# A change to a kernel

A Trainium2 kernel in raw Bass. Each change is traced through the code before it is run; then its result is given, and at the end why.

## The inputs

From the reference program:

~~~python
kernel_name = 'mk_macaron_d1_jaxref_r8_023bc1'
_drawn_inputs = setup_inputs
def setup_inputs(seed: int=0):
    np.random.seed(seed)
    _w = jnp.asarray
    def _L0_attn_setup():
        import jax, jax.numpy as jnp
        import numpy as np
        KEY_DIM = 16
        key = jax.random.key(seed)
        k1, k2, k3, k4, k5 = jax.random.split(key, 5)
        B, N, D, H, KD, VD = (2, 256, 128, 16, 16, 64)
        return {'x': jax.random.normal(k1, (B, N, D), dtype=jnp.float32), 'query_proj': jax.random.normal(k2, (H, KD, D), dtype=jnp.float32) * 0.02, 'key_proj': jax.random.normal(k3, (H, KD, D), dtype=jnp.float32) * 0.02, 'value_proj': jax.random.normal(k4, (H, VD, D), dtype=jnp.float32) * 0.02, 'output_proj': jax.random.normal(k5, (D, H, VD), dtype=jnp.float32) * 0.02}
    _L0_attn_in = _L0_attn_setup()
    def _L0_ffn_setup():
        import jax, jax.numpy as jnp
        import numpy as np
        NS, L, H = (8, 256, 128)
        M, E, K = (512, 8, 2)
        EPS = 1e-09
        key = jax.random.key(seed)
        ks = jax.random.split(key, 5)
        s = 0.02
        return {'x': jax.random.normal(ks[0], (NS, L, H), jnp.float32), 'Wr': jax.random.normal(ks[1], (H, E), jnp.float32) * s, 'br': jnp.zeros((E,), jnp.float32), 'W1': jax.random.normal(ks[2], (E, H, M), jnp.float32) * s, 'b1': jnp.zeros((E, M), jnp.float32), 'W2': jax.random.normal(ks[3], (E, M, H), jnp.float32) * s, 'b2': jnp.zeros((E, H), jnp.float32)}
    _L0_ffn_in = _L0_ffn_setup()
    _d = {'L0_attn_x': _L0_attn_in['x'], 'L0_attn_query_proj': _L0_attn_in['query_proj'], 'L0_attn_key_proj': _L0_attn_in['key_proj'], 'L0_attn_value_proj': _L0_attn_in['value_proj'], 'L0_attn_output_proj': _L0_attn_in['output_proj'], 'L0_ffn_Wr': _L0_ffn_in['Wr'], 'L0_ffn_br': _L0_ffn_in['br'], 'L0_ffn_W1': _L0_ffn_in['W1'], 'L0_ffn_b1': _L0_ffn_in['b1'], 'L0_ffn_W2': _L0_ffn_in['W2'], 'L0_ffn_b2': _L0_ffn_in['b2']}
    _x0 = _d['L0_attn_x']
    _d['L0_attn_x'] = jax.random.normal(jax.random.fold_in(jax.random.key(seed), 1), (2, 1024, 128), dtype=_x0.dtype)
    del _x0
    return _d
def setup_inputs(seed=0):
    import zlib
    import numpy as np
    out = dict(_drawn_inputs(seed))
    spreads = {'L0_ffn_br': (0.0, 0.1), 'L0_ffn_b1': (0.0, 0.469), 'L0_ffn_b2': (0.0, 0.1)}
    factors = {'L0_attn_query_proj': 8.0,
     'L0_attn_key_proj': 8.0,
     'L0_attn_value_proj': 8.0,
     'L0_attn_output_proj': 8.0}
    for name, (base, spread) in spreads.items():
        noise = np.random.default_rng([zlib.crc32(name.encode()), seed]).standard_normal(out[name].shape)
        drawn = base * np.exp(spread * noise) if base else spread * noise
        out[name] = jnp.asarray(drawn.astype(out[name].dtype))
    for name, factor in factors.items():
        out[name] = (out[name] * factor).astype(out[name].dtype)
    return out
~~~

## The kernel

This version passes the check below.

~~~python
import concourse.bass as bass
from concourse import mybir
from contextlib import ExitStack
F32 = mybir.dt.float32
F32R = mybir.dt.float32r
ALU = mybir.AluOpType
ACT = mybir.ActivationFunctionType
AX = mybir.AxisListType
P = 128
D = 128
B, N = 2, 1024
TOK = B * N
NT = TOK // P
GR = TOK // 512
TPG = NT // GR
E, M = 8, 512
MC = M // P
H, KD, VD = 16, 16, 64
MT = N // P
NP = H // 2
PAIRS = B * NP
STEPS = PAIRS * MT
ERING, VRING, SLOTS = 8, 4, 3
LEAD = 5
LN_EPS = 1e-5
EPS = 1e-9
SCALE = float(KD) ** -0.5
C_ID, C_PRI = 0, P
C_W = P + E
def macaron_kernel(nc, x, cst, wqk, wv, wo, wr, br, w1, b1, w2, b2, out):
    ctx = ExitStack()
    with ctx:
        def sem(name):
            return ctx.enter_context(nc.semaphore(name))
        def sb(name, shape, dt, stack=ctx):
            return stack.enter_context(nc.sbuf_tensor(name, shape, dt))
        ps = ctx.enter_context(nc.psum_tensor("ps", [P, 8 * 512], F32))
        def bank(b, n=1):
            return ps[:, b * 512:(b + n) * 512]
        xt = sb("xt", [P, NT, D], F32)
        xhi = sb("xhi", [P, TOK], F32R)
        xlo = sb("xlo", [P, TOK], F32R)
        xn = sb("xn", [P, 2, TPG, D], F32)
        consts = sb("consts", [P, C_W], F32)
        ident = consts[:, C_ID:C_ID + P]
        priority = consts[:, C_PRI:C_PRI + E]
        stats = sb("stats", [P, NT, 6], F32)
        mv = sb("mv", [P, NT, 2], F32)
        rstd = sb("rstd", [P, NT], F32)
        mark = sb("mark", [P, 8], F32)
        mhalf = sb("mhalf", [P, TPG], F32)
        wr_sb = sb("wr_sb", [P, E], F32)
        br_sb = sb("br_sb", [P, E], F32)
        b1_sb = sb("b1_sb", [P, 2, MC], F32)
        b2_sb = sb("b2_sb", [P, E], F32)
        w1raw = sb("w1raw", [P, 2, M], F32)
        w2raw = sb("w2raw", [P, 2, MC * D], F32)
        w1hi = sb("w1hi", [P, 2, M], F32R)
        w1lo = sb("w1lo", [P, 2, M], F32R)
        w2hi = sb("w2hi", [P, 2, MC * D], F32R)
        w2lo = sb("w2lo", [P, 2, MC * D], F32R)
        ffn = ExitStack()
        gb = sb("gb", [P, 2, TOK], F32, ffn)
        hf = sb("hf", [P, MC, 512], F32, ffn)
        hhi = sb("hhi", [P, 2, MC, 512], F32R, ffn)
        xf = sb("xf", [P, TOK], F32, ffn)
        hlo = sb("hlo", [P, 2, MC, 512], F32R, ffn)
        ysc = sb("ysc", [P, 2, 512], F32, ffn)
        pr = sb("pr", [P, NT, E], F32, ffn)
        gw = sb("gw", [P, NT, E], F32, ffn)
        pick = sb("pick", [P, 2, NT, E], F32, ffn)
        rest = sb("rest", [P, NT, E], F32, ffn)
        rcol = sb("rcol", [P, NT], F32, ffn)
        col = sb("col", [P, NT], F32, ffn)
        gte = sb("gte", [P, E, NT], F32, ffn)
        gT = sb("gT", [P, P], F32, ffn)
        acc = sb("acc", [P, TOK], F32, ffn)
        ffn.close()
        att = ExitStack()
        oT1 = ExitStack()
        oT_b1 = sb("oT_b1", [P, NP, N], F32, oT1)
        oT1.close()
        V = sb("V", [P, NT, H * VD], F32, att)
        oT_b0 = sb("oT_b0", [P, NP, N], F32, att)
        oT = (oT_b0, oT_b1)
        qs = sb("qs", [P, 2, N], F32R, att)
        ks = sb("ks", [P, 2, N], F32R, att)
        wo_sb = sb("wo_sb", [P, NP, D], F32, att)
        vs = sb("vs", [P, VRING, 2 * VD], F32, att)
        nmax = sb("nmax", [P, ERING], F32, att)
        esum = sb("esum", [P, ERING], F32, att)
        rsum = sb("rsum", [P, 2 * VRING], F32, att)
        early = ExitStack()
        sthi = sb("sthi", [P, 4, 512], F32R, early)
        stlo = sb("stlo", [P, 4, 512], F32R, early)
        wqkraw = sb("wqkraw", [P, 4 * P], F32, early)
        wqkhi = sb("wqkhi", [P, 4 * P], F32R, early)
        wqklo = sb("wqklo", [P, 4 * P], F32R, early)
        wvraw = sb("wvraw", [P, H * VD], F32, early)
        wvhi = sb("wvhi", [P, H * VD], F32R, early)
        wvlo = sb("wvlo", [P, H * VD], F32R, early)
        early.close()
        ef = sb("ef", [P, ERING, N], F32, att)
        att.close()
        qkd = nc.dram_tensor("qk_parts", [2, H, 2, KD, TOK], F32, kind="Internal").ap()
        gd = [nc.dram_tensor(f"gates{f}", [P, P], F32, kind="Internal").ap() for f in range(2)]
        x_v = x.rearrange("b n d -> (b n) d").rearrange("(g t p) d -> g p t d", g=GR, p=P)
        out_v = out.rearrange("b n d -> (b n) d").rearrange("(g t p) d -> g p t d", g=GR, p=P)
        s_x = [sem(f"s_x{g}") for g in range(GR)]
        s_cst = sem("s_cst")
        s_fill = sem("s_fill")
        s_out = sem("s_out")
        class Norm:
            def __init__(self, k, src):
                self.k, self.src = k, src
                self.back = sem(f"n{k}_back")
                self.res = sem(f"n{k}_res")
                self.st = sem(f"n{k}_st")
                self.mv = sem(f"n{k}_mv")
                self.eps = sem(f"n{k}_eps")
                self.rstd = sem(f"n{k}_rstd")
                self.xn = sem(f"n{k}_xn")
                self.fwd = sem(f"n{k}_fwd")
                self.x32 = sem(f"n{k}_x32")
                self.hi = sem(f"n{k}_hi")
                self.lo = sem(f"n{k}_lo")
        norms = [Norm(0, None), Norm(1, acc), Norm(2, None), Norm(3, acc)]
        def back_bank(n, g):
            return g if n.k == 2 else (4, 5, 0, 1)[g]
        def back_pe(pe, n, g):
            for t in range(TPG):
                at = (g * TPG + t) * P
                last = nc.tensor.transpose(bank(back_bank(n, g))[:, t * P:(t + 1) * P], n.src[:, at:at + P], ident)
            last.then_inc(n.back, 1)
        def residual_dve(dve, n, g):
            dve.wait_ge(n.back, g - 1 if n.k == 2 else g + 1)
            xg = xt[:, g * TPG:(g + 1) * TPG, :]
            nc.vector.tensor_tensor(xg, xg, bank(back_bank(n, g)).rearrange("p (t d) -> p t d", d=D),
                                    ALU.add).then_inc(n.res, 1)
        def forward_pe(pe, n, g):
            pe.wait_ge(n.xn, g + 1)
            if g >= 2:
                pe.wait_ge(n.lo, g - 1)
            for t in range(TPG):
                last = nc.tensor.transpose(bank(6 + g % 2)[:, t * P:(t + 1) * P], xn[:, g % 2, t, :], ident)
            last.then_inc(n.fwd, 1)
        def norm_pe(pe, n, F):
            for g in range(GR + 1):
                if g < GR:
                    forward_pe(pe, n, g)
                if g > 0:
                    logits_pe(pe, F, g - 1)
        def high_act(act, n, g):
            cols = slice(g * 512, (g + 1) * 512)
            act.wait_ge(n.fwd, g + 1)
            if n.k != 1:
                nc.scalar.activation(xf[:, cols], bank(6 + g % 2), ACT.Copy).then_inc(n.x32, 1)
            nc.scalar.activation(xhi[:, cols], bank(6 + g % 2), ACT.Copy).then_inc(n.hi, 1)
        def norm_act(act, n):
            for g in range(GR):
                high_act(act, n, g)
        def norm_pool(pool, n):
            for g in range(GR):
                r = rstd[:, g * TPG:(g + 1) * TPG]
                pool.wait_ge(n.mv, g + 1)
                nc.gpsimd.tensor_scalar(r, mv[:, g * TPG:(g + 1) * TPG, 1], LN_EPS, None, ALU.add).then_inc(n.eps, 1)
                pool.wait_ge(n.eps, g + 1)
                nc.gpsimd.tensor_tensor(r, r, mhalf[:, :], ALU.pow).then_inc(n.rstd, 1)
        def statistics_dve(dve, n, g):
            if n.k == 0:
                dve.wait_ge(s_x[g], 16)
            elif n.k == 2 and g < 2:
                dve.wait_ge(s_res, TPG * (g + 1))
            else:
                residual_dve(dve, n, g)
                dve.wait_ge(n.res, g - 1 if n.k == 2 else g + 1)
            for t in range(g * TPG, (g + 1) * TPG):
                last = nc.vector.bn_stats(stats[:, t, :], xt[:, t, :])
            last.then_inc(n.st, 1)
            dve.wait_ge(n.st, g + 1)
            for t in range(g * TPG, (g + 1) * TPG):
                last = nc.vector.bn_aggr(mv[:, t, :], stats[:, t, :])
            last.then_inc(n.mv, 1)
        def scaled_dve(dve, n, g):
            dve.wait_ge(n.rstd, g + 1)
            if g >= 2:
                dve.wait_ge(n.fwd, g - 1)
            for t in range(TPG):
                a = g * TPG + t
                last = nc.vector.tensor_scalar(xn[:, g % 2, t, :], xt[:, a, :], mv[:, a, 0:1], rstd[:, a:a + 1],
                                               ALU.subtract, ALU.mult)
            last.then_inc(n.xn, 1)
        def low_dve(dve, n, g):
            cols = slice(g * 512, (g + 1) * 512)
            dve.wait_ge(n.hi, g + 1)
            nc.vector.tensor_tensor(xlo[:, cols], bank(6 + g % 2), xhi[:, cols].bitcast(F32),
                                    ALU.subtract).then_inc(n.lo, 1)
        def norm_dve(dve, n):
            done = 2 if n.k == 2 else 0
            for g in range(done, GR + 2):
                if g < GR:
                    statistics_dve(dve, n, g)
                if done <= g - 1 < GR:
                    scaled_dve(dve, n, g - 1)
                if g >= 2:
                    low_dve(dve, n, g - 2)
        class Ffn:
            def __init__(self, f, n, after):
                self.f, self.n, self.after = f, n, after
                self.logit = sem(f"f{f}_logit")
                self.sh = sem(f"f{f}_sh")
                self.ex = sem(f"f{f}_ex")
                self.lg = sem(f"f{f}_lg")
                self.chain = sem(f"f{f}_chain")
                self.g = sem(f"f{f}_g")
                self.gT = sem(f"f{f}_gT")
                self.gTs = sem(f"f{f}_gTs")
                self.gd = sem(f"f{f}_gd")
                self.acc0 = sem(f"f{f}_acc0")
                self.whi = sem(f"f{f}_whi")
                self.wready = sem(f"f{f}_wready")
                self.h = sem(f"f{f}_h")
                self.gelu = sem(f"f{f}_gelu")
                self.hi = sem(f"f{f}_hi")
                self.lo = sem(f"f{f}_lo")
                self.y = sem(f"f{f}_y")
                self.scaled = sem(f"f{f}_scaled")
                self.acc = sem(f"f{f}_acc")
                self.w = [sem(f"f{f}_w{u}") for u in range(2)]
                self.gb = [sem(f"f{f}_gb{u}") for u in range(2)]
                self.b1 = [sem(f"f{f}_b1{u}") for u in range(2)]
        ffns = [Ffn(0, norms[0], norms[1]), Ffn(1, norms[2], norms[3])]
        Y0 = A0 = 2
        S0 = L0 = 4
        SKEW = 3
        def load_expert(q, F, e, u):
            q.dma_start(w1raw[:, u, :], w1[bass.ds(e, 1), :, :].rearrange("a p n -> (a p) n")).then_inc(F.w[u], 16)
            q.dma_start(w2raw[:, u, :], w2[bass.ds(e, 1), :, :].rearrange("a p n -> (a p) n")).then_inc(F.w[u], 16)
        def load_gates(q, F, e, u):
            src = gd[F.f].rearrange("a b -> (a b)").rearrange("(e n) -> e n", e=E)[bass.ds(e, 1), :]
            q.dma_start(gb[:, u, :], src.broadcast_to([P, TOK])).then_inc(F.gb[u], 16)
        def load_bias(q, F, e, u):
            q.dma_start(b1_sb[:, u, :], b1[bass.ds(e, 1), :, :].rearrange("a p n -> (a p) n")).then_inc(F.b1[u], 16)
        def first_weights_sync(sp, F):
            for e in range(2):
                load_expert(sp, F, e, e)
                load_bias(sp, F, e, e)
        def first_weights_act(act, F):
            act.wait_ge(F.w[0], 32)
            high_weights(F, 0)
        def first_weights_pool(pool, F):
            pool.wait_ge(F.whi, 1)
            low_weights(F, 0)
        def high_weights(F, u):
            nc.scalar.activation(w1hi[:, u, :], w1raw[:, u, :], ACT.Copy)
            nc.scalar.activation(w2hi[:, u, :], w2raw[:, u, :], ACT.Copy).then_inc(F.whi, 1)
        def low_weights(F, u):
            nc.gpsimd.tensor_tensor(w1lo[:, u, :], w1raw[:, u, :], w1hi[:, u, :].bitcast(F32), ALU.subtract)
            nc.gpsimd.tensor_tensor(w2lo[:, u, :], w2raw[:, u, :], w2hi[:, u, :].bitcast(F32),
                                    ALU.subtract).then_inc(F.wready, 1)
        def ffn_sync(sp, F):
            sp.wait_ge(F.gTs, 1)
            sp.dma_start(gd[F.f], gT[:, :]).then_inc(F.gd, 16)
            sp.wait_ge(F.gd, 16)
            for e in range(2):
                load_gates(sp, F, e, e)
            with sp.Fori(0, E // 2 - 1) as i:
                for u in range(2):
                    sp.wait_ge(F.wready, i * 2 + (u + 1))
                    load_expert(sp, F, i * 2 + (u + 2), u)
                for u in range(2):
                    sp.wait_ge(F.gelu, i * 32 + 16 * (u + 1))
                    load_bias(sp, F, i * 2 + (u + 2), u)
                    sp.wait_ge(F.scaled, i * 8 + (S0 + 4 * (u + 1)))
                    load_gates(sp, F, i * 2 + (u + 2), u)
        def ffn_units(eng, body):
            body(0, True, False)
            with eng.Fori(1, E // 2 - 1) as i:
                body(i, False, False)
            body(E // 2 - 1, False, True)
        def next_expert(i, s):
            return s % GR == 0 and not (isinstance(i, int) and i == E // 2 - 1 and s >= GR)
        def logits_pe(pe, F, g):
            pe.wait_ge(F.n.x32, g + 1)
            for t in range(g * TPG, (g + 1) * TPG):
                last = nc.tensor.matmul(bank(5)[:, t * E:(t + 1) * E], xf[:, t * P:(t + 1) * P], wr_sb[:, :],
                                        start=True, stop=True)
            last.then_inc(F.logit, 1)
        def ffn_pe(pe, F):
            pe.wait_ge(F.n.lo, GR)
            def hidden(i, s, mc):
                u, tt = (s // GR) % 2, s % GR
                if tt == 0 and mc == 0:
                    pe.wait_ge(F.wready, i * 2 + (s // GR + 1))
                if not (isinstance(i, int) and i == 0 and s == 0):
                    pe.wait_ge(F.gelu, i * 32 + (4 * s + mc - 3))
                w = slice(mc * P, (mc + 1) * P)
                cols = slice(tt * 512, (tt + 1) * 512)
                nc.tensor.matmul(bank(mc), w1lo[:, u, w], xhi[:, cols], start=True, stop=False)
                nc.tensor.matmul(bank(mc), w1hi[:, u, w], xlo[:, cols], start=False, stop=False)
                nc.tensor.matmul(bank(mc), w1hi[:, u, w], xhi[:, cols], start=False, stop=True).then_inc(F.h, 1)
            def output(i, s, mc):
                u, tt = s // GR, s % GR
                if mc == 0:
                    pe.wait_ge(F.scaled, i * 8 + (s + S0 - 3))
                pe.wait_ge(F.lo, i * 32 + (4 * s + mc + 1 + L0))
                w = slice(mc * D, (mc + 1) * D)
                y = bank(4 + s % 4)
                nc.tensor.matmul(y, w2lo[:, u, w], hhi[:, s % 2, mc, :], start=(mc == 0), stop=False)
                nc.tensor.matmul(y, w2hi[:, u, w], hlo[:, s % 2, mc, :], start=False, stop=False)
                last = nc.tensor.matmul(y, w2hi[:, u, w], hhi[:, s % 2, mc, :], start=False, stop=(mc == MC - 1))
                if mc == MC - 1:
                    last.then_inc(F.y, 1)
            for mc in range(MC):
                hidden(0, 0, mc)
            def body(i, first, last):
                for s in range(2 * GR):
                    if first and s == 2:
                        pe.wait_ge(F.g, 1)
                        nc.tensor.transpose(bank(7)[:, 0:P], gte[:, :, :].rearrange("p e t -> p (e t)"),
                                            ident).then_inc(F.gT, 1)
                    for mc in range(MC):
                        if not (last and s == 2 * GR - 1):
                            hidden(i, s + 1, mc)
                        if first and s == 3 and mc == 0:
                            pe.wait_ge(F.gTs, 1)
                        output(i, s, mc)
            ffn_units(pe, body)
            pe.wait_ge(F.gelu, GR * E * MC)
            for g in range(GR):
                pe.wait_ge(F.acc, A0 + GR * (E - 1) + g + 1)
                back_pe(pe, F.after, g)
        def ffn_act(act, F):
            act.wait_ge(F.sh, 1)
            nc.scalar.activation(pr[:, :, :], pr[:, :, :], ACT.Exp).then_inc(F.ex, 1)
            def front(i, s):
                u = s // GR % 2
                if s % GR == 0:
                    act.wait_ge(F.b1[u], i * 16 + (s // (2 * GR) + 1) * 16)
                for mc in range(MC):
                    act.wait_ge(F.h, i * 32 + (4 * s + mc + 1))
                    act.wait_ge(F.lo, i * 32 + (4 * s + mc + 1))
                    nc.scalar.activation(hf[:, mc, :], bank(mc), ACT.Gelu,
                                         bias=b1_sb[:, u, mc:mc + 1]).then_inc(F.gelu, 1)
            def back(i, s):
                if next_expert(i, s):
                    u = (s // GR + 1) % 2
                    e = i * 2 + s // GR
                    act.wait_ge(F.y, e * 4 + Y0)
                    act.wait_ge(F.w[u], (i + (s // GR + 1) // 2) * 32 + 32)
                    high_weights(F, u)
            def body(i, first, last):
                for s in range(2 * GR):
                    if not (last and s == 2 * GR - 1):
                        front(i, s + 1)
                    back(i, s)
            front(0, 0)
            ffn_units(act, body)
        def ffn_pool(pool, F):
            nc.gpsimd.memset(acc[:, :], 0.0).then_inc(F.acc0, 1)
            if F.f == 0:
                first_weights_pool(pool, F)
                att_weights_pool(pool)
            def body(i, first, last):
                for s in range(2 * GR):
                    tt = s % GR
                    pool.wait_ge(F.scaled, i * 8 + (s + 1 + S0))
                    a = acc[:, tt * 512:(tt + 1) * 512]
                    nc.gpsimd.tensor_tensor(a, a, ysc[:, s % 2, :], ALU.add).then_inc(F.acc, 1)
                    if tt == GR - 2 and not last:
                        pool.wait_ge(F.whi, i * 2 + (s // GR + 3))
                        low_weights(F, s // GR)
            pool.wait_ge(F.whi, 2)
            low_weights(F, 1)
            pool.wait_ge(F.acc0, 1)
            ffn_units(pool, body)
        def ffn_dve(dve, F):
            dve.wait_ge(F.logit, GR)
            nc.vector.tensor_tensor(pr[:, :, :], bank(5)[:, 0:NT * E].rearrange("p (t e) -> p t e", e=E),
                                    br_sb[:, :].unsqueeze(1).broadcast_to([P, NT, E]), ALU.add).then_inc(F.lg, 1)
            dve.wait_ge(F.lg, 1)
            nc.vector.tensor_reduce(col[:, :], pr[:, :, :], AX.X, ALU.max).then_inc(F.lg, 1)
            dve.wait_ge(F.lg, 2)
            nc.vector.tensor_tensor(pr[:, :, :], pr[:, :, :], col[:, :].unsqueeze(2).broadcast_to([P, NT, E]),
                                    ALU.subtract).then_inc(F.sh, 1)
            nc.vector.memset(mark[:, 0 + 4 * F.f:1 + 4 * F.f], 0.0).then_inc(F.scaled, S0)
            nc.vector.memset(mark[:, 1 + 4 * F.f:2 + 4 * F.f], 0.0).then_inc(F.acc, A0)
            nc.vector.memset(mark[:, 2 + 4 * F.f:3 + 4 * F.f], 0.0).then_inc(F.y, Y0)
            nc.vector.memset(mark[:, 3 + 4 * F.f:4 + 4 * F.f], 0.0).then_inc(F.lo, L0)
            def router():
                count = [0]
                def link(ins):
                    count[0] += 1
                    ins.then_inc(F.chain, 1)
                def linked():
                    dve.wait_ge(F.chain, count[0])
                def over(t):
                    return t.unsqueeze(2).broadcast_to([P, NT, E])
                dve.wait_ge(F.ex, 1)
                link(nc.vector.tensor_reduce(col[:, :], pr[:, :, :], AX.X, ALU.add))
                yield
                linked()
                link(nc.vector.reciprocal(rcol[:, :], col[:, :]))
                yield
                linked()
                link(nc.vector.tensor_tensor(pr[:, :, :], pr[:, :, :], over(rcol[:, :]), ALU.mult))
                for k in range(2):
                    src = (pr, rest)[k]
                    one = pick[:, k, :, :]
                    yield
                    linked()
                    link(nc.vector.tensor_reduce(col[:, :], src[:, :, :], AX.X, ALU.max))
                    yield
                    linked()
                    link(nc.vector.tensor_tensor(one, src[:, :, :], over(col[:, :]), ALU.is_equal))
                    yield
                    linked()
                    link(nc.vector.tensor_tensor(gw[:, :, :], one, priority.unsqueeze(1).broadcast_to([P, NT, E]),
                                                 ALU.mult))
                    yield
                    linked()
                    link(nc.vector.tensor_reduce(col[:, :], gw[:, :, :], AX.X, ALU.max))
                    yield
                    linked()
                    link(nc.vector.tensor_tensor(one, gw[:, :, :], over(col[:, :]), ALU.is_equal))
                    if k == 0:
                        yield
                        linked()
                        link(nc.vector.scalar_tensor_tensor(rest[:, :, :], one, -2.0, pr[:, :, :], ALU.mult, ALU.add))
                yield
                linked()
                link(nc.vector.tensor_tensor(gw[:, :, :], pick[:, 0, :, :], pick[:, 1, :, :], ALU.add))
                yield
                linked()
                link(nc.vector.tensor_tensor(gw[:, :, :], gw[:, :, :], pr[:, :, :], ALU.mult))
                for last in range(2):
                    yield
                    linked()
                    link(nc.vector.tensor_reduce(col[:, :], gw[:, :, :], AX.X, ALU.add))
                    yield
                    linked()
                    link(nc.vector.tensor_scalar(col[:, :], col[:, :], EPS, None, ALU.add))
                    yield
                    linked()
                    link(nc.vector.reciprocal(rcol[:, :], col[:, :]))
                    yield
                    linked()
                    if not last:
                        link(nc.vector.tensor_tensor(gw[:, :, :], gw[:, :, :], over(rcol[:, :]), ALU.mult))
                nc.vector.scalar_tensor_tensor(gte[:, :, :].rearrange("p e t -> p t e"), gw[:, :, :], 0.5,
                                               over(rcol[:, :]), ALU.mult, ALU.mult).then_inc(F.g, 1)
            def front(i, s, gates=iter(())):
                dve.wait_ge(F.y, i * 8 + (s + Y0 - 1))
                for mc in range(MC):
                    dve.wait_ge(F.gelu, i * 32 + (4 * s + mc + 1))
                    nc.vector.tensor_copy(hhi[:, s % 2, mc, :], hf[:, mc, :]).then_inc(F.hi, 1)
                    next(gates, None)
                    dve.wait_ge(F.hi, i * 32 + (4 * s + mc + 1))
                    nc.vector.tensor_tensor(hlo[:, s % 2, mc, :], hf[:, mc, :], hhi[:, s % 2, mc, :].bitcast(F32),
                                            ALU.subtract).then_inc(F.lo, 1)
                    next(gates, None)
            def back(i, s):
                u, tt = s // GR, s % GR
                if tt == 0:
                    dve.wait_ge(F.gb[u], i * 16 + 16)
                dve.wait_ge(F.y, i * 8 + (s + 1 + Y0))
                dve.wait_ge(F.acc, i * 8 + (s + A0 - 1))
                nc.vector.scalar_tensor_tensor(ysc[:, s % 2, :], bank(4 + s % 4), b2_sb[:, bass.ds(i * 2 + u, 1)],
                                               gb[:, u, tt * 512:(tt + 1) * 512], ALU.add,
                                               ALU.mult).then_inc(F.scaled, 1)
            def body(i, first, last):
                for s in range(2 * GR):
                    if not (last and s + SKEW >= 2 * GR):
                        front(i, s + SKEW)
                    back(i, s)
            gates = router()
            for _ in range(3):
                next(gates)
            for s in range(SKEW):
                front(0, s, gates)
            for _ in gates:
                pass
            dve.wait_ge(F.gT, 1)
            nc.vector.tensor_copy(gT[:, :], bank(7)[:, 0:P]).then_inc(F.gTs, 1)
            ffn_units(dve, body)
        s_wv = sem("s_wv")
        s_wqk = sem("s_wqk")
        s_whi = sem("s_whi")
        s_wlo = sem("s_wlo")
        s_qk = sem("s_qk")
        s_qkhi = sem("s_qkhi")
        s_qklo = sem("s_qklo")
        s_st = [sem(f"s_st{u}") for u in range(4)]
        s_v = sem("s_v")
        s_va = sem("s_va")
        s_wo = sem("s_wo")
        s_pair = [sem(f"s_pair{u}") for u in range(2)]
        s_s = sem("s_s")
        s_max = sem("s_max")
        s_exp = sem("s_exp")
        s_rs = sem("s_rs")
        s_vs = sem("s_vs")
        s_av = [sem(f"s_av{half}") for half in range(2)]
        s_o = [sem(f"s_o{half}") for half in range(2)]
        s_op = sem("s_op")
        s_res = sem("s_res")
        V_BANKS = (4, 5, 0, 1)
        UNITS = [(what, hg, g) for g in range(GR) for what in range(2) for hg in range(2)]
        PAIR_DMAS = 6
        HEADS = 2 * STEPS
        def slot_bank(u):
            return 2 * (u % SLOTS)
        def first_step(k):
            return k * MT
        def last_step(k):
            return k * MT + MT - 1
        def att_weights_sync(sp):
            sp.dma_start(wqkraw[:, :], wqk).then_inc(s_wqk, 16)
            sp.dma_start(wvraw[:, :], wv).then_inc(s_wv, 16)
            sp.dma_start(wo_sb[:, :, :], wo.rearrange("(p hh) v d -> (hh v) p d", hh=2)).then_inc(s_wo, 16)
        def att_weights_act(act):
            act.wait_ge(s_wqk, 16)
            nc.scalar.activation(wqkhi[:, :], wqkraw[:, :], ACT.Copy).then_inc(s_whi, 1)
            act.wait_ge(s_wv, 16)
            nc.scalar.activation(wvhi[:, :], wvraw[:, :], ACT.Copy).then_inc(s_whi, 1)
        def att_weights_pool(pool):
            pool.wait_ge(s_whi, 1)
            nc.gpsimd.tensor_tensor(wqklo[:, :], wqkraw[:, :], wqkhi[:, :].bitcast(F32), ALU.subtract).then_inc(s_wlo, 1)
            pool.wait_ge(s_whi, 2)
            nc.gpsimd.tensor_tensor(wvlo[:, :], wvraw[:, :], wvhi[:, :].bitcast(F32), ALU.subtract).then_inc(s_wlo, 1)
        def att_sync(sp):
            def load_pair(k):
                b, p = divmod(k, NP)
                u = k % 2
                cols = slice(b * N, (b + 1) * N)
                for hh in range(2):
                    for part in range(2):
                        rows = slice(hh * 64 + 2 * part * KD, hh * 64 + 2 * (part + 1) * KD)
                        src = qkd[0, 2 * p + hh:2 * p + hh + 1, part, :, cols].broadcast_to([2, KD, N])
                        sp.dma_start(qs[rows, u, :].bitcast(F32), src).then_inc(s_pair[u], 16)
                    rows = slice(hh * 64, hh * 64 + 64)
                    src = qkd[1, 2 * p + hh, :, :, cols].rearrange("c k n -> (c k) n")
                    src = src.unsqueeze(0).broadcast_to([2, 2 * KD, N])
                    sp.dma_start(ks[rows, u, :].bitcast(F32), src).then_inc(s_pair[u], 16)
            def stage(n):
                what, hg, g = UNITS[n]
                sp.wait_ge(s_qklo, n + 1)
                rows = slice(hg * 8, hg * 8 + 8)
                for part, st in enumerate((sthi, stlo)):
                    dst = qkd[what, rows, part, :, g * 512:(g + 1) * 512]
                    sp.dma_start(dst, st[:, n % 4, :].bitcast(F32)).then_inc(s_st[n % 4], 16)
            early_units = len(UNITS) * 3 // 4
            for n in range(early_units):
                stage(n)
            for u in range(4):
                sp.wait_ge(s_st[u], 32 * len(UNITS) // B // 4)
            load_pair(0)
            for n in range(early_units, len(UNITS)):
                stage(n)
            load_pair(1)
            for u in range(4):
                sp.wait_ge(s_st[u], 32 * len(UNITS) // 4)
            for k in range(2, PAIRS):
                sp.wait_ge(s_s, 2 * first_step(k - 1))
                load_pair(k)
        def att_pe(pe):
            n = norms[1]
            for g in range(2):
                forward_pe(pe, n, g)
            pe.wait_ge(s_wlo, 2)
            def values(unit):
                t, half = divmod(unit, 2)
                if unit == 2:
                    pe.wait_ge(n.res, GR)
                if unit >= 4:
                    pe.wait_ge(s_va, unit - 3)
                w = slice(half * 512, (half + 1) * 512)
                cols = slice(t * P, (t + 1) * P)
                o = bank(V_BANKS[unit % 4])
                nc.tensor.matmul(o, xlo[:, cols], wvhi[:, w], start=True, stop=False)
                nc.tensor.matmul(o, xhi[:, cols], wvlo[:, w], start=False, stop=False)
                nc.tensor.matmul(o, xhi[:, cols], wvhi[:, w], start=False, stop=True).then_inc(s_v, 1)
            for u, (what, hg, g) in enumerate(UNITS):
                if what == 0 and hg == 0:
                    pe.wait_ge(n.lo, g + 1)
                if u >= 2:
                    pe.wait_ge(s_qklo, u - 1)
                cols = slice(g * 512, (g + 1) * 512)
                w = slice((what * 2 + hg) * P, (what * 2 + hg + 1) * P)
                o = bank(2 + u % 2)
                nc.tensor.matmul(o, wqklo[:, w], xhi[:, cols], start=True, stop=False)
                nc.tensor.matmul(o, wqkhi[:, w], xlo[:, cols], start=False, stop=False)
                nc.tensor.matmul(o, wqkhi[:, w], xhi[:, cols], start=False, stop=True).then_inc(s_qk, 1)
                values(u)
                if u % 4 == 1 and g < 2:
                    forward_pe(pe, n, g + 2)
            for unit in range(len(UNITS), 2 * NT):
                values(unit)
            pe.wait_ge(s_va, 2 * NT)
            pe.wait_ge(s_qklo, len(UNITS))
            pe.wait_ge(s_wo, 16)
            def scores(u):
                if u >= HEADS:
                    return
                t, x = divmod(u, 2)
                k, m = divmod(t, MT)
                if m == 0 and x == 0:
                    pe.wait_ge(s_pair[k % 2], 16 * PAIR_DMAS * (k // 2 + 1))
                if u >= SLOTS:
                    pe.wait_ge(s_exp, u - SLOTS + 1)
                rows = slice(x * 64, (x + 1) * 64)
                for half in range(2):
                    last = nc.tensor.matmul(bank(slot_bank(u) + half), ks[rows, k % 2, m * P:(m + 1) * P],
                                            qs[rows, k % 2, half * 512:(half + 1) * 512], start=True, stop=True)
                last.then_inc(s_s, 1)
            def products(t, half):
                k, m = divmod(t, MT)
                pe.wait_ge(s_exp, 2 * t + 2)
                pe.wait_ge(s_vs, t + 1)
                if m == 0 and k > 0:
                    pe.wait_ge(s_o[half], k)
                if half == 1 and m == 0 and k >= NP:
                    pe.wait_ge(s_res, k - NP + 1)
                for x in range(2):
                    last = nc.tensor.matmul(bank(6 + half)[x * VD:(x + 1) * VD, :], vs[:, t % VRING, x * VD:(x + 1) * VD],
                                            ef[:, (2 * t + x) % ERING, half * 512:(half + 1) * 512],
                                            start=(m == 0), stop=(m == MT - 1))
                last.then_inc(s_av[half], 1)
            def outproj(b, j, o):
                for p in range(NP):
                    last = nc.tensor.matmul(o, oT[b][:, p, j * P:(j + 1) * P], wo_sb[:, p, :],
                                            start=(p == 0), stop=(p == NP - 1))
                return last
            for u in range(LEAD):
                scores(u)
            for t in range(STEPS):
                scores(2 * t + LEAD)
                scores(2 * t + LEAD + 1)
                products(t, 0)
                k, m = divmod(t, MT)
                if m == 0 and k >= NP:
                    pe.wait_ge(s_o[0], k)
                    pe.wait_ge(s_o[1], k)
                    outproj(0, k - NP, bank(7)[:, 0:D]).then_inc(s_op, 1)
                products(t, 1)
            for g in range(2, GR):
                pe.wait_ge(s_o[g - 2], PAIRS)
                for tt in range(TPG):
                    last = outproj(1, (g - 2) * TPG + tt, bank(back_bank(norms[2], g))[:, tt * D:(tt + 1) * D])
                last.then_inc(norms[2].back, 1)
        def att_act(act):
            for g in range(2):
                high_act(act, norms[1], g)
            def values(unit):
                t, half = divmod(unit, 2)
                act.wait_ge(s_v, unit + 1)
                nc.scalar.activation(V[:, t, half * 512:(half + 1) * 512], bank(V_BANKS[unit % 4]),
                                     ACT.Copy).then_inc(s_va, 1)
            for n, (what, hg, g) in enumerate(UNITS):
                act.wait_ge(s_qk, n + 1)
                if n >= 4:
                    act.wait_ge(s_st[n % 4], 32 * (n // 4))
                nc.scalar.activation(sthi[:, n % 4, :], bank(2 + n % 2), ACT.Copy,
                                     scale=(SCALE, 1.0)[what]).then_inc(s_qkhi, 1)
                values(n)
                if n % 4 == 1 and g < 2:
                    high_act(act, norms[1], g + 2)
            for unit in range(len(UNITS), 2 * NT):
                values(unit)
            def exps(u):
                c = u % ERING
                act.wait_ge(s_max, u + 1)
                if u >= ERING:
                    act.wait_ge(s_av[1], (u - ERING) // 2 + 1)
                nc.scalar.activation(ef[:, c, :], bank(slot_bank(u), 2), ACT.Exp, bias=nmax[:, c:c + 1],
                                     accum_out=esum[:, c:c + 1]).then_inc(s_exp, 1)
            def second_half(k):
                b, p = divmod(k, NP)
                act.wait_ge(s_av[1], last_step(k) + 1)
                nc.scalar.activation(oT[b][:, p, 512:1024], bank(7), ACT.Copy).then_inc(s_o[1], 1)
            for u in range(4):
                act.wait_ge(s_st[u], 32 * len(UNITS) // 4)
            for u in range(HEADS):
                exps(u)
                for k in range(PAIRS - 1):
                    if u == 2 * last_step(k) + 5:
                        second_half(k)
            second_half(PAIRS - 1)
        def att_dve(dve):
            n = norms[1]
            statistics_dve(dve, n, 0)
            statistics_dve(dve, n, 1)
            scaled_dve(dve, n, 0)
            statistics_dve(dve, n, 2)
            scaled_dve(dve, n, 1)
            low_dve(dve, n, 0)
            statistics_dve(dve, n, 3)
            low_dve(dve, n, 1)
            scaled_dve(dve, n, 2)
            for u, (what, hg, g) in enumerate(UNITS):
                dve.wait_ge(s_qkhi, u + 1)
                nc.vector.scalar_tensor_tensor(stlo[:, u % 4, :], bank(2 + u % 2), (SCALE, 1.0)[what],
                                               sthi[:, u % 4, :].bitcast(F32), ALU.mult,
                                               ALU.subtract).then_inc(s_qklo, 1)
                if u == 1:
                    scaled_dve(dve, n, 3)
                if u % 4 == 2 and g < 2:
                    low_dve(dve, n, g + 2)
            def maxima(u):
                c = u % ERING
                dve.wait_ge(s_s, u + 1)
                nc.vector.tensor_reduce(nmax[:, c:c + 1], bank(slot_bank(u), 2), AX.X, ALU.max,
                                        negate=True).then_inc(s_max, 1)
            def inverses(t):
                c, r = 2 * t % ERING, 2 * (t % VRING)
                dve.wait_ge(s_exp, 2 * t + 2)
                nc.vector.reciprocal(rsum[:, r:r + 2], esum[:, c:c + 2]).then_inc(s_rs, 1)
            def first_half(k):
                b, p = divmod(k, NP)
                dve.wait_ge(s_av[0], last_step(k) + 1)
                nc.vector.tensor_copy(oT[b][:, p, 0:512], bank(6)).then_inc(s_o[0], 1)
            def residual(j):
                dve.wait_ge(s_op, j + 1)
                nc.vector.tensor_tensor(xt[:, j, :], xt[:, j, :], bank(7)[:, 0:D], ALU.add).then_inc(s_res, 1)
            for u in range(HEADS):
                maxima(u)
                if u % 2 == 1 and u >= 3:
                    inverses((u - 3) // 2)
                for k in range(PAIRS - 1):
                    if u == 2 * last_step(k) + 5:
                        first_half(k)
                    if k >= NP - 1 and u == 2 * first_step(k + 1) + 6:
                        residual(k - NP + 1)
            inverses(STEPS - 1)
            for g in range(2):
                statistics_dve(dve, norms[2], g)
            first_half(PAIRS - 1)
            for g in range(2):
                scaled_dve(dve, norms[2], g)
        def att_pool(pool):
            for t in range(STEPS):
                k, m = divmod(t, MT)
                b, p = divmod(k, NP)
                r = 2 * (t % VRING)
                pool.wait_ge(s_rs, t + 1)
                if t >= VRING:
                    pool.wait_ge(s_av[1], t - VRING + 1)
                nc.gpsimd.tensor_tensor(vs[:, t % VRING, :].rearrange("q (h v) -> q h v", h=2),
                                        V[:, b * MT + m, p * 2 * VD:(p + 1) * 2 * VD].rearrange("q (h v) -> q h v", h=2),
                                        rsum[:, r:r + 2].unsqueeze(2).broadcast_to([P, 2, VD]),
                                        ALU.mult).then_inc(s_vs, 1)
        block = ctx.enter_context(nc.Block())
        @block.sync
        def _(sp):
            sp.dma_start(xt[:, 0:TPG, :], x_v[0]).then_inc(s_x[0], 16)
            sp.dma_start(consts[:, :], cst).then_inc(s_cst, 16)
            for g in range(1, GR):
                sp.dma_start(xt[:, g * TPG:(g + 1) * TPG, :], x_v[g]).then_inc(s_x[g], 16)
            sp.dma_start(wr_sb[:, :], wr).then_inc(s_cst, 16)
            sp.dma_start(br_sb[:, :], br.unsqueeze(0).broadcast_to([P, E])).then_inc(s_cst, 16)
            sp.dma_start(b2_sb[:, :], b2).then_inc(s_cst, 16)
            first_weights_sync(sp, ffns[0])
            att_weights_sync(sp)
            ffn_sync(sp, ffns[0])
            att_sync(sp)
            first_weights_sync(sp, ffns[1])
            ffn_sync(sp, ffns[1])
            for g in range(GR):
                sp.wait_ge(norms[3].res, g + 1)
                sp.dma_start(out_v[g], xt[:, g * TPG:(g + 1) * TPG, :]).then_inc(s_out, 16)
            sp.wait_ge(s_out, 16 * GR)
            for F in ffns:
                sp.wait_ge(F.gd, 16)
        @block.gpsimd
        def _(pool):
            nc.gpsimd.memset(mhalf[:, :], -0.5).then_inc(s_fill, 1)
            pool.wait_ge(s_fill, 1)
            norm_pool(pool, norms[0])
            ffn_pool(pool, ffns[0])
            norm_pool(pool, norms[1])
            att_pool(pool)
            first_weights_pool(pool, ffns[1])
            norm_pool(pool, norms[2])
            ffn_pool(pool, ffns[1])
        @block.scalar
        def _(act):
            act.wait_ge(s_cst, 64)
            first_weights_act(act, ffns[0])
            norm_act(act, norms[0])
            att_weights_act(act)
            ffn_act(act, ffns[0])
            att_act(act)
            first_weights_act(act, ffns[1])
            norm_act(act, norms[2])
            ffn_act(act, ffns[1])
        @block.vector
        def _(dve):
            dve.wait_ge(s_cst, 64)
            norm_dve(dve, norms[0])
            ffn_dve(dve, ffns[0])
            att_dve(dve)
            norm_dve(dve, norms[2])
            ffn_dve(dve, ffns[1])
            for g in range(GR):
                residual_dve(dve, norms[3], g)
        @block.tensor
        def _(pe):
            pe.wait_ge(s_cst, 64)
            norm_pe(pe, norms[0], ffns[0])
            ffn_pe(pe, ffns[0])
            att_pe(pe)
            norm_pe(pe, norms[2], ffns[1])
            ffn_pe(pe, ffns[1])
def kernel(L0_attn_x, L0_attn_query_proj, L0_attn_key_proj, L0_attn_value_proj, L0_attn_output_proj,
           L0_ffn_Wr, L0_ffn_br, L0_ffn_W1, L0_ffn_b1, L0_ffn_W2, L0_ffn_b2):
    import numpy as np
    import concourse.bacc as bacc
    from concourse.bass_utils import run_bass_kernel_spmd
    query = np.asarray(L0_attn_query_proj).reshape(KD, H, D).transpose(1, 0, 2)
    key = np.asarray(L0_attn_key_proj)
    consts = np.zeros((P, C_W), np.float32)
    consts[:, C_ID:C_ID + P] = np.eye(P)
    consts[:, C_PRI:] = E - np.arange(E)
    arrays = {
        "x": L0_attn_x,
        "cst": consts,
        "wqk": np.concatenate([query.reshape(H * KD, D), key.reshape(H * KD, D)]).T,
        "wv": np.asarray(L0_attn_value_proj).reshape(H * VD, D).T,
        "wo": np.asarray(L0_attn_output_proj).transpose(1, 2, 0),
        "wr": L0_ffn_Wr,
        "br": L0_ffn_br,
        "w1": L0_ffn_W1,
        "b1": np.asarray(L0_ffn_b1).reshape(E, MC, P).transpose(0, 2, 1),
        "w2": np.asarray(L0_ffn_W2).reshape(E, MC, P, D).transpose(0, 2, 1, 3).reshape(E, P, MC * D),
        "b2": np.asarray(L0_ffn_b2).T,
    }
    nc = bacc.Bacc("TRN2", target_bir_lowering=False, num_devices=1)
    feed, args = {}, []
    for name, a in arrays.items():
        a = np.ascontiguousarray(a)
        feed[f"in_{name}"] = a
        args.append(nc.dram_tensor(f"in_{name}", a.shape, F32, kind="ExternalInput").ap())
    args.append(nc.dram_tensor("out_0", (B, N, D), F32, kind="ExternalOutput").ap())
    macaron_kernel(nc, *args)
    return run_bass_kernel_spmd(nc, [feed], core_ids=[0]).results[0]["out_0"]
~~~

## The check

Each version is built for the chip and then run in the instruction-level simulator with its race detector on. The run must end, and the outputs must be finite and agree with the reference within bounds. A version can fail by a data race, a semaphore race, a deadlock, NaN or inf, wrong values, a read of memory that it has not written, or a refusal by the build. The simulator fills memory that was never written with NaN and refuses most reads of bytes that still belong to an earlier tile.

## Change 1, to the kernel above

~~~diff
--- before.py
+++ after.py
@@ -61,6 +61,7 @@
         w2lo = sb("w2lo", [P, 2, MC * D], F32R)
         ffn = ExitStack()
         gb = sb("gb", [P, 2, TOK], F32, ffn)
+        acc = sb("acc", [P, TOK], F32, ffn)
         hf = sb("hf", [P, MC, 512], F32, ffn)
         hhi = sb("hhi", [P, 2, MC, 512], F32R, ffn)
         xf = sb("xf", [P, TOK], F32, ffn)
@@ -74,13 +75,21 @@
         col = sb("col", [P, NT], F32, ffn)
         gte = sb("gte", [P, E, NT], F32, ffn)
         gT = sb("gT", [P, P], F32, ffn)
-        acc = sb("acc", [P, TOK], F32, ffn)
         ffn.close()
         att = ExitStack()
         oT1 = ExitStack()
         oT_b1 = sb("oT_b1", [P, NP, N], F32, oT1)
         oT1.close()
         V = sb("V", [P, NT, H * VD], F32, att)
+        early = ExitStack()
+        first_oT = sb("first_oT", [P, N], F32, early)
+        sthi = sb("sthi", [P, 4, 512], F32R, early)
+        stlo = sb("stlo", [P, 4, 512], F32R, early)
+        wqkhi = sb("wqkhi", [P, 4 * P], F32R, early)
+        wqklo = sb("wqklo", [P, 4 * P], F32R, early)
+        wvhi = sb("wvhi", [P, H * VD], F32R, early)
+        wvlo = sb("wvlo", [P, H * VD], F32R, early)
+        early.close()
         oT_b0 = sb("oT_b0", [P, NP, N], F32, att)
         oT = (oT_b0, oT_b1)
         qs = sb("qs", [P, 2, N], F32R, att)
@@ -90,16 +99,10 @@
         nmax = sb("nmax", [P, ERING], F32, att)
         esum = sb("esum", [P, ERING], F32, att)
         rsum = sb("rsum", [P, 2 * VRING], F32, att)
-        early = ExitStack()
-        sthi = sb("sthi", [P, 4, 512], F32R, early)
-        stlo = sb("stlo", [P, 4, 512], F32R, early)
-        wqkraw = sb("wqkraw", [P, 4 * P], F32, early)
-        wqkhi = sb("wqkhi", [P, 4 * P], F32R, early)
-        wqklo = sb("wqklo", [P, 4 * P], F32R, early)
-        wvraw = sb("wvraw", [P, H * VD], F32, early)
-        wvhi = sb("wvhi", [P, H * VD], F32R, early)
-        wvlo = sb("wvlo", [P, H * VD], F32R, early)
-        early.close()
+        raw = ExitStack()
+        wqkraw = sb("wqkraw", [P, 4 * P], F32, raw)
+        wvraw = sb("wvraw", [P, H * VD], F32, raw)
+        raw.close()
         ef = sb("ef", [P, ERING, N], F32, att)
         att.close()
         qkd = nc.dram_tensor("qk_parts", [2, H, 2, KD, TOK], F32, kind="Internal").ap()
@@ -549,15 +552,15 @@
                 for part, st in enumerate((sthi, stlo)):
                     dst = qkd[what, rows, part, :, g * 512:(g + 1) * 512]
                     sp.dma_start(dst, st[:, n % 4, :].bitcast(F32)).then_inc(s_st[n % 4], 16)
-            early_units = len(UNITS) * 3 // 4
-            for n in range(early_units):
+            half = len(UNITS) // B
+            for n in range(half):
                 stage(n)
             for u in range(4):
-                sp.wait_ge(s_st[u], 32 * len(UNITS) // B // 4)
+                sp.wait_ge(s_st[u], 32 * half // 4)
             load_pair(0)
-            for n in range(early_units, len(UNITS)):
+            load_pair(1)
+            for n in range(half, len(UNITS)):
                 stage(n)
-            load_pair(1)
             for u in range(4):
                 sp.wait_ge(s_st[u], 32 * len(UNITS) // 4)
             for k in range(2, PAIRS):
@@ -570,8 +573,10 @@
             pe.wait_ge(s_wlo, 2)
             def values(unit):
                 t, half = divmod(unit, 2)
-                if unit == 2:
+                if unit == 8:
                     pe.wait_ge(n.res, GR)
+                if half == 0 and t % TPG == 0:
+                    pe.wait_ge(n.lo, t // TPG + 1)
                 if unit >= 4:
                     pe.wait_ge(s_va, unit - 3)
                 w = slice(half * 512, (half + 1) * 512)
@@ -581,8 +586,7 @@
                 nc.tensor.matmul(o, xhi[:, cols], wvlo[:, w], start=False, stop=False)
                 nc.tensor.matmul(o, xhi[:, cols], wvhi[:, w], start=False, stop=True).then_inc(s_v, 1)
             for u, (what, hg, g) in enumerate(UNITS):
-                if what == 0 and hg == 0:
-                    pe.wait_ge(n.lo, g + 1)
+                pe.wait_ge(n.lo, g + 1)
                 if u >= 2:
                     pe.wait_ge(s_qklo, u - 1)
                 cols = slice(g * 512, (g + 1) * 512)
@@ -591,11 +595,10 @@
                 nc.tensor.matmul(o, wqklo[:, w], xhi[:, cols], start=True, stop=False)
                 nc.tensor.matmul(o, wqkhi[:, w], xlo[:, cols], start=False, stop=False)
                 nc.tensor.matmul(o, wqkhi[:, w], xhi[:, cols], start=False, stop=True).then_inc(s_qk, 1)
-                values(u)
-                if u % 4 == 1 and g < 2:
-                    forward_pe(pe, n, g + 2)
-            for unit in range(len(UNITS), 2 * NT):
-                values(unit)
+                values(2 * u)
+                values(2 * u + 1)
+                if u in (1, 3):
+                    forward_pe(pe, n, u // 2 + 2)
             pe.wait_ge(s_va, 2 * NT)
             pe.wait_ge(s_qklo, len(UNITS))
             pe.wait_ge(s_wo, 16)
@@ -662,11 +665,10 @@
                     act.wait_ge(s_st[n % 4], 32 * (n // 4))
                 nc.scalar.activation(sthi[:, n % 4, :], bank(2 + n % 2), ACT.Copy,
                                      scale=(SCALE, 1.0)[what]).then_inc(s_qkhi, 1)
-                values(n)
-                if n % 4 == 1 and g < 2:
-                    high_act(act, norms[1], g + 2)
-            for unit in range(len(UNITS), 2 * NT):
-                values(unit)
+                values(2 * n)
+                values(2 * n + 1)
+                if n in (1, 3):
+                    high_act(act, norms[1], n // 2 + 2)
             def exps(u):
                 c = u % ERING
                 act.wait_ge(s_max, u + 1)
@@ -676,10 +678,11 @@
                                      accum_out=esum[:, c:c + 1]).then_inc(s_exp, 1)
             def second_half(k):
                 b, p = divmod(k, NP)
+                if k == 1:
+                    for u in range(4):
+                        act.wait_ge(s_st[u], 32 * len(UNITS) // 4)
                 act.wait_ge(s_av[1], last_step(k) + 1)
                 nc.scalar.activation(oT[b][:, p, 512:1024], bank(7), ACT.Copy).then_inc(s_o[1], 1)
-            for u in range(4):
-                act.wait_ge(s_st[u], 32 * len(UNITS) // 4)
             for u in range(HEADS):
                 exps(u)
                 for k in range(PAIRS - 1):
@@ -704,8 +707,9 @@
                                                ALU.subtract).then_inc(s_qklo, 1)
                 if u == 1:
                     scaled_dve(dve, n, 3)
-                if u % 4 == 2 and g < 2:
-                    low_dve(dve, n, g + 2)
+                    low_dve(dve, n, 2)
+                if u == 3:
+                    low_dve(dve, n, 3)
             def maxima(u):
                 c = u % ERING
                 dve.wait_ge(s_s, u + 1)
@@ -717,6 +721,9 @@
                 nc.vector.reciprocal(rsum[:, r:r + 2], esum[:, c:c + 2]).then_inc(s_rs, 1)
             def first_half(k):
                 b, p = divmod(k, NP)
+                if k == 1:
+                    for u in range(4):
+                        dve.wait_ge(s_st[u], 32 * len(UNITS) // 4)
                 dve.wait_ge(s_av[0], last_step(k) + 1)
                 nc.vector.tensor_copy(oT[b][:, p, 0:512], bank(6)).then_inc(s_o[0], 1)
             def residual(j):
~~~

### Trace

1. The hunks, in order.
 - SBUF: `acc` moves to just after `gb`. `sthi`, `stlo`, `wqkhi`, `wqklo`, `wvhi` and `wvlo` move under `oT_b0`, behind a spacer `first_oT`. Only `wqkraw` and `wvraw` stay under `ef`.
 - Sync: eight units are staged, then `load_pair(0)` and `load_pair(1)`, then the other eight.
 - PE: `n.res` is awaited at unit 8 instead of 2. `n.lo` waits are added. Two value units run per projection unit, and the forwards come at u=1 and 3.
 - ACT: value order and `high_act` follow, and the `s_st` wait moves into `second_half(1)`.
 - DVE: `low_dve` calls move to u=1 and 3, and `first_half(1)` gains `s_st` waits.

2. Byte map, from the start of the ffn region.
 - FFN: `gb` 0-16K, `acc` 16-24K, `hf` 24-32K, `hhi` 32-48K, `xf` 48-56K, `hlo` 56-72K, `ysc` 72-76K, router tiles from 76K for 3712 bytes.
 - Attention: `V` 0-64K (4K per token tile) and `oT_b1` 0-32K. The early group has the spacer 64-68K, `sthi` 68-76K, `stlo` 76-84K, `wqkhi`/`wqklo` 84-88K, `wvhi`/`wvlo` 88-96K. `oT_b0` is 64-96K, then `qs`, `ks`, `wo_sb` and the small tiles, then raw under `ef`.
 - The weight parts are written during the first FFN, and the FFN ends below 80K, so 84K and above is clear of it. The footprint shrinks.

3. Does `V` overwrite `acc` too early? `acc` is `V` tiles 4 and 5, so units 8 to 11. PE waits `n.res` at 4 before unit 8. Each residual follows `n.back`, which the last transpose of `acc` increments, and ACT writes tile 4 only after `s_v` 9. That orders it. Tiles 0-3 cover `gb`, whose last DVE read precedes the `F.acc` count PE awaited before the back transposes.

4. Does the second FFN's `memset(acc)` hit live `oT_b1`? Pool first runs `norm_pool(norms[2])`, ending on `n.mv` 4. The g=3 statistics follow a residual that waited `n.back` 2, incremented after the last output projection of batch 1. All reads of `oT_b1` are finished. Pool's own `V` reads are covered as well: PE's products waited `s_vs`.

5. `stlo` now lies over `gT` and the other router tiles. The DMA reading `gT` finished before sync passed `F.gd`; the gate loads followed and DVE waited `F.gb`. `sthi` over `hlo` and `ysc` is written after `s_qk`, from a PE that had awaited all of `F.acc`. Both close.

6. Early group under `oT_b0`. Pair 0 touches only plane p=0, the spacer. Pair 1 writes 68-72K, on `sthi`, and both `first_half(1)` and `second_half(1)` first wait `s_st[u]` at 32*16/4 = 128, all staging DMAs. Later planes cover the split weights, whose PE reads precede the scores. Raw under `ef`: PE waited `s_wlo` 2 before any score, so the subtractions are done. The removed ACT wait before `exps` guarded staging under `ef`, and staging is no longer there.

7. Sync. Units 0-7 are g=0,1, the 1024 tokens of batch 0; each `s_st[u]` gets two units times 32 = 64, which is 32*8/4. Pairs 0 and 1 read only batch 0 columns. Those later staging DMAs write other columns. For k≥2 the 128 wait stands.

8. Progress. At u=1 PE runs units 2 and 3, then `forward_pe(2)`, needing `xn` 3 and `lo` 1. ACT's `high_act(2)` at n=1 waits `fwd` 3. DVE at u=1 does `scaled_dve(3)` (needs `fwd` 2) and `low_dve(2)` (needs `hi` 3). At u=3 `forward_pe(3)` needs `xn` 4 and `lo` 2. At u=4 `lo` 2 is present, at u=8 `lo` 3, at u=12 `lo` 4. ACT at n=4 waits `s_st[0]` 32, from stage 0. No cycle shows. Unit 2u+1 ends at 31, matching `s_va` 32.

9. PSUM banks of the value units. `V_BANKS = (4, 5, 0, 1)`, and `back_bank` for norm 1 is also `(4, 5, 0, 1)[g]`. So units 0-3 write the very banks that residuals 0-3 read. What orders them once the unit 2 wait is gone? Before unit 0 PE has `n.lo` at 1 from `pe.wait_ge(n.lo, g + 1)`. DVE reaches `low_dve(dve, n, 0)` after `statistics_dve` 0, 1 and 2, so residuals 0-2 (banks 4, 5, 0) are finished: units 0, 1 and 2 are safe.

10. Unit 3 writes bank 1, read by residual 3. In `att_dve` `statistics_dve(dve, n, 3)` comes after `low_dve(dve, n, 0)`, so `n.lo` 1 says nothing of it. PE's waits up to unit 3 are: `xn` 1 and 2 (`scaled_dve(1)` is before statistics 3), `s_wlo` 2, `n.lo` 1 at u=0, the same at u=1, and `n.lo` 1 at unit 0. The `s_qklo` wait begins at u=2, `s_va` at unit 4, and the added `n.lo` wait fires only at t=0, 4, 8, 12. Unit 3 (t=1, half=1) meets none. `n.res` 4 is awaited only at unit 8.

11. So PE's `start=True` matmul into bank 1 and DVE's `tensor_tensor` reading bank 1 over the same partitions are unordered. Formerly unit 2's `n.res` 4 covered units 2 and 3. In time, DVE would probably finish first, since PE has some fifteen matmuls to issue after `n.lo` 1; nothing enforces it. The Trainium skill's PSUM page says the hardware does not arbitrate a TensorE write against a VectorE access in one bank and quadrant, and raises a collision error.

12. Weighing. Layout, staging and progress close. The one fault is bank 1: unit 3's write against residual 3's read. It lacks an ordering on every schedule, even where the values come out right. The forecast is that the race detector reports a data race in PSUM.

Verdict before the run: it fails with a data race (chance of passing: 7 in 100).

### Result

The version failed with a data race.

~~~text
PsumBankConflict: PSUM bank conflict (core 0): PE WRITE(ps) and the earlier DVE READ(ps) both use PSUM bank 1, partitions 0-31, and nothing orders them: the earlier instruction is DVE instruction #409 and engine PE is only synchronized with DVE instructions through #408.
Prior Instruction I-3582 : DVE TensorTensor wait:S[n1_back]>=4 out=[dt.float32@xt_set+1536:[[2048, 128], [1, 512]]] in=[dt.float32@xt_set+1536:[[2048, 128], [1, 512]], dt.float32@ps_set+512:[[4096, 128], [1, 512]]] op=AluOpType.add  update:S[n1_res]++1
Current Instruction I-6202 :  PE Matmult out=[dt.float32@ps_set+512:[[4096, 128], [1, 512]]] in=[dt.float32r@wvhi_set+512:[[1024, 128], [1, 512]], dt.float32r@xlo_set+128:[[2048, 128], [1, 128]]] start_tensor_calc=True stop_tensor_calc=False tile_size=(128, 128) tile_position=(0, 0) 
~~~

## Trying a fix

Step 10 found this fault. The prior instruction, residual 3, waits `S[n1_back]>=4`, reads bank 1 at `ps_set+512` and increments `n1_res`; the current `Matmult` is unit 3's first, with `wvhi_set+512` and `xlo_set+128`. PE knows DVE only through #408, and the read is #409.

~~~diff
--- before.py
+++ after.py
@@ -574,5 +574,5 @@
             def values(unit):
                 t, half = divmod(unit, 2)
-                if unit == 8:
+                if unit == 3:
                     pe.wait_ge(n.res, GR)
                 if half == 0 and t % TPG == 0:
~~~

With `n.res` 4 awaited at unit 3, PE is ordered after the read of bank 1, and still before units 8 to 11 reach `acc`. DVE issues residual 3 after `low_dve(0)`, which needs only `fwd` 1 and `hi` 1, both supplied before unit 3, so no cycle appears. Units 0 to 2 are covered by `n.lo` 1. No count or space changes. The remaining risk is another fault in the moved layout that this one hid. Chance of passing: 88 in 100.

The patched version passed the check.

The run confirms that waiting for `n.res` 4 at unit 3 orders the bank 1 accesses, and that no fault hidden behind this one stops the check; the patched version was not run on a chip. The patch cures the fault and keeps the rest of the change. It gives up only the freedom of unit 3 to run before residual 3 finishes. Units 4 to 7 never had it: PE reaches them after `forward_pe(2)`, whose wait for `n.xn` 3 needs `scaled_dve(2)`, and DVE issues that after `statistics_dve(3)`. Units 8 to 11 stay covered, since their writes come later.

## Why change 1 failed

Two engines must not access one PSUM bank and quadrant without an order between them. The rule comes from the message; the Trainium skill's PSUM page says that an overlap raises `PSUM_COLLISION` and the reader mostly gets wrong data, so a run on a chip can come out wrong. Before the change, `pe.wait_ge(n.res, GR)` at `unit == 2` protected unit 3. Whether the accesses would overlap in time was not run.

The trace in hindsight. The forecast before the first run was right. Steps 9 and 10 decided it, by clearing units 0 to 2 and listing PE's waits up to unit 3. Step 11's fifteen matmuls recount correctly: five groups of three precede unit 3 after `n.lo` 1. The patched version differs from the failing one only in where `n.res` is awaited, so its pass bears out, as far as the simulator checks, what steps 3 to 8 conclude about the moved `acc`, the early group under `oT_b0`, the staging order and progress. No second fault was named.

To carry over. When a wait is moved to a later trip of a loop, list every bank and buffer that the skipped trips touch and find, for each earlier conflicting access on another engine, a remaining wait whose increment comes from that access or from an instruction ordered after it. A wait moved to suit a new SBUF overlay may also have been guarding PSUM banks.
